# A change to a kernel

A Trainium2 kernel in raw Bass. Each change is traced through the code before it is run; then its result is given, and at the end why.

## The inputs

The reference program's inputs, by name, type and shape:

~~~text
L0_attn_hidden_states: float32 [32, 256, 128]
L0_attn_Wq: float32 [128, 128]
L0_attn_bq: float32 [128]
L0_attn_Wk: float32 [128, 128]
L0_attn_bk: float32 [128]
L0_attn_Wv: float32 [128, 128]
L0_attn_bv: float32 [128]
L0_attn_rel_bias: float32 [32, 16]
L0_ffn_w_up: float32 [512, 128]
L0_ffn_w_down: float32 [128, 512]
L1_attn_w_attn: float32 [128, 384]
L1_attn_b_attn: float32 [384]
L1_attn_w_proj: float32 [128, 128]
L1_attn_b_proj: float32 [128]
L1_ffn_Wr: float32 [128, 8]
L1_ffn_W1: float32 [8, 128, 512]
L1_ffn_b1: float32 [8, 512]
L1_ffn_W2: float32 [8, 512, 128]
L1_ffn_b2: float32 [8, 128]
L2_attn_W_in: float32 [512, 128]
L2_attn_conv_w: float32 [256, 1, 4]
L2_attn_conv_b: float32 [256]
L2_attn_W_x: float32 [96, 256]
L2_attn_W_dt: float32 [256, 64]
L2_attn_b_dt: float32 [256]
L2_attn_log_A: float32 [256, 16]
L2_attn_D_param: float32 [256]
L2_attn_W_out: float32 [128, 256]
L2_attn_ln_w: float32 [128]
L2_attn_ln_b: float32 [128]
L2_ffn_router_weight: float32 [32, 128]
L2_ffn_e_score_bias: float32 [32]
L2_ffn_gate_up_proj: float32 [32, 128, 128]
L2_ffn_down_proj: float32 [32, 128, 64]
L2_ffn_shared_gate_w: float32 [128, 128]
L2_ffn_shared_up_w: float32 [128, 128]
L2_ffn_shared_down_w: float32 [128, 128]
L3_attn_Wz: float32 [128, 128]
L3_attn_bz: float32 [128]
L3_attn_Wh: float32 [128, 128]
L3_attn_bh: float32 [128]
L3_attn_swish_beta: float32 []
L3_attn_ln_gamma: float32 [128]
L3_attn_ln_beta: float32 [128]
L3_ffn_U1: float32 [128, 32]
L3_ffn_V1: float32 [32, 512]
L3_ffn_b1: float32 [512]
L3_ffn_U2: float32 [512, 32]
L3_ffn_V2: float32 [32, 128]
L3_ffn_b2: float32 [128]
~~~

## The kernel

This version passes the check below. Parts that the changes do not touch are left out, as marked.

~~~python
import math
from contextlib import ExitStack
import numpy as np
import concourse.bass as bass
from concourse import mybir
F32 = mybir.dt.float32
BF16 = mybir.dt.bfloat16
HOST_BF16 = mybir.dt.np(BF16)
ALU = mybir.AluOpType
ACT = mybir.ActivationFunctionType
AX = mybir.AxisListType
P = 128
B, S, D = 32, 256, 128
# ... lines 14 to 17 left out
def wait(eng, sem, value):
    if not isinstance(value, int) or value > 0:
        eng.wait_ge(sem, value)
# ... lines 21 to 105 left out
def attention(nc, res, name, w, causal, held):
# ... lines 107 to 110 left out
    BAND = 160
    FIRST = 8
    K0Q, K1Q = S, (P if causal else S)
    with ExitStack() as ctx:
# ... lines 115 to 137 left out
        SA = [sc.ps(f"SA{i}", [P, 2 * S]) for i in range(2)]
# ... lines 139 to 174 left out
        else:
# ... lines 176 to 179 left out
            bias = BiasSetup(nc, sc, w, bmax, bexp, BAND, [Sx[0], Sx[1], SA[0]], probs)
        def pair(bank, wd):
            return bank[:, 0:2 * wd].rearrange("p (u q) -> p u q", u=2)
        with nc.Block() as block:
            @block.sync
            def _(sp):
# ... lines 186 to 188 left out
                def constants(k, sem):
# ... lines 190 to 193 left out
                    sp.wait_ge(bias.crows_stored, NPART * 16)
                    sp.dma_start(Qp[k][CROW:CROW + 6], bias.crows).then_inc(sem, 16)
# ... lines 196 to 206 left out
                def step(b, k, a, x_, m, c, p):
# ... lines 208 to 231 left out
                    if not causal and b == -3:
                        bias.store(sp)
# ... lines 234 to 291 left out
            def _(act):
                if not causal:
                    bias.load(act)
# ... lines 295 to 298 left out
                    bias.copy_lines(act)
# ... lines 300 to 317 left out
                def split(bb):
# ... lines 319 to 321 left out
                    nc.scalar.activation(qk32[:, 0:S], TURN[:, 0:S], ACT.Identity, bias=bqs[:], scale=scale)\
                        .then_inc(s["qk_ev"], 1)
                    nc.scalar.activation(qk32[:, S:2 * S], TURN[:, S:2 * S], ACT.Identity, bias=bqk[:, 1:2])\
# ... lines 325 to 332 left out
                def step(b, k, a, x_, m, c, p):
                    for j in range(8):
                        if c:
# ... lines 336 to 338 left out
                            nc.scalar.activation(probs[:, at:at + 2, 0:K0Q], pair(SA[j % 2], K0Q), ACT.Exp)\
                                .then_inc(s["ea_done"], 1)
                            wait(act, s["sb_mm"], 8 * b + j + 1)
                            nc.scalar.activation(probs[:, at:at + 2, K0Q:K0Q + K1Q], pair(SB, K1Q), ACT.Exp)\
# ... lines 343 to 363 left out
                    if not causal and b == -2:
# ... lines 365 to 367 left out
                        bias.place(act)
                run_steps(act, step)
            @block.vector
            def _(v):
# ... lines 372 to 449 left out
                def step(b, k, a, x_, m, c, p):
# ... lines 451 to 458 left out
                    if not causal and b == -3:
                        bias.split(v)
# ... lines 461 to 520 left out
            def _(pe):
                if not causal:
                    bias.look_up(pe)
# ... lines 524 to 589 left out
                uses = {"T": (3, "xt_ready", 1), "K": (3, "qk_ev", 2), "Y": (-1, "yt_ev", 1),
                        "M": (1, "mrow_ready", 1), "V": (3, "v_ready", 2), "R": (-1, "pr_done", 1)}
                order = [u for u in uses if causal or u not in "YR"]
                def claim(use, b):
                    at = order.index(use)
                    for n, u in enumerate(order):
                        off, sem, times = uses[u]
                        done = b + off + (1 if n < at else 0)
                        wait(pe, s[sem], times * max(0, min(done, B)) + (1 if u == "R" else 0))
                def step(b, k, a, x_, m, c, p):
# ... lines 600 to 605 left out
                    for j in range(8):
# ... lines 607 to 612 left out
                        if m and j == LATE + 1:
                            wait(pe, s["mp_ready"], b + 2)
                            claim("M", b)
# ... lines 616 to 620 left out
                        if causal and p and j == 4:
                            wait(pe, s["cseq"], 3 * 4 * b)
                            claim("Y", b)
# ... lines 624 to 626 left out
                        if causal and p and j == 7:
                            wait(pe, s["yt_ev"], b)
                            wait(pe, s["bplaced"], NPART * 16)
                            claim("R", b)
# ... lines 631 to 636 left out
                        if b == -2 and j == LATE:
                            pe.wait_ge(s["consts"], (BUF if causal else 6) * 16)
                            if not causal:
                                pe.wait_ge(bias.placed, 16)
# ... lines 641 to 646 left out
                        if not causal and b == -1 and j == LATE:
                            pe.wait_ge(s["thr_ready"], 2)
                            pe.wait_ge(bias.band_placed, NPART * 16)
# ... lines 650 to 661 left out
                        if a and j == 5:
                            claim("V", b)
# ... lines 664 to 671 left out
                        if a and j == 0:
                            wait(pe, s["xn_ready"], 2 * bb + 2)
                            claim("T", b)
# ... lines 675 to 677 left out
                        if a and j == 1:
                            wait(pe, s["xt_ready"], bb + 1)
                            claim("K", b)
# ... lines 681 to 695 left out
        self.NPART, self.N = NPART, N = 3, 512
# ... lines 697 to 711 left out
        NPART, N, lparts = self.NPART, self.N, self.lparts
# ... lines 713 to 718 left out
        N = self.N
# ... lines 720 to 731 left out
        N, line = self.N, self.line
# ... lines 733 to 736 left out
        N, line, lrest, lparts, seq = self.N, self.line, self.lrest, self.lparts, self.seq
# ... lines 738 to 778 left out
def ternary_ffn(nc, res, name):
    x, ident = res["x"], res["ident"]
    C = 4
    norm_factors(nc, res, name + "n", then="rms")
    with ExitStack() as ctx:
# ... lines 784 to 793 left out
        U = [sc.ps(f"U{i}", [P, GT]) for i in range(3)]
# ... lines 795 to 842 left out
        def _(act):
            def step(g, k, on):
# ... lines 845 to 848 left out
                if on(1):
                    wait(act, sq_done, C * g)
                    wait(act, down_mm, g)
                    for c in range(C):
                        n = C * (g + 1) + c
                        wait(act, up_mm, n + 1)
                        nc.scalar.activation(hT[(k + 1) % 2][:, c], U[(C * (k + 1) + c) % 2][:],
# ... lines 856 to 858 left out
        def _(pe):
            def step(g, k, on):
# ... lines 861 to 866 left out
                if on(1):
                    wait(pe, xt_ready, g + 2)
                    for c in range(C):
                        n = C * (g + 1) + c
                        wait(pe, gelu, n - 1)
                        nc.tensor.matmul(U[(C * (k + 1) + c) % 2][:], wu[:, c], xnT[(k + 1) % 2][:],
# ... lines 873 to 891 left out
    def load(sp, only=None):
# ... lines 893 to 903 left out
def routed_weights(nc, res, w):
    return held_weights(nc, res, "routed", {"wr": [P, 32], "bias": [P, G, 32], "fresh": [P, G, 32],
                                            "wg": [P, 17, P], "wu": [P, 17, P],
                                            "wd": [P, 17, P]}, w)
def state_weights(nc, res, w):
    half, vec = [P, 2, P], [P, 2]
    return held_weights(nc, res, "state", {"win": [P, 4, P], "cw": [P, 4, 2 * P], "la": [P, 2, 16], "cbias": vec,
                                           "bdt": vec, "dpar": vec, "lnw": [P, 1], "lnb": [P, 1], "wdl": half,
                                           "wbc": half, "wdt": half, "wout": half, "sel": ([P, 32, P], BF16)}, w)
def lowrank_ffn(nc, res, name, out):
    x, ident = res["x"], res["ident"]
    C, R = 4, 32
# ... lines 916 to 918 left out
    with ExitStack() as ctx:
# ... lines 920 to 925 left out
        U = [sc.ps(f"U{c}", [P, GT]) for c in range(C)]
# ... lines 927 to 965 left out
        def _(act):
            act.wait_ge(loaded, LOADS)
            def step(g, k, on):
# ... lines 969 to 972 left out
                if on(1):
                    wait(act, up_mm, g + 2)
                    wait(act, q_mm, g)
                    for c in range(C):
                        nc.scalar.activation(hT[(k + 1) % 2][:, c], U[c][:], ACT.Gelu_apprx_tanh,
                                             bias=b1[:, c:c + 1]).then_inc(gelu, 1)
            straight(act, step, GROUPS, 3)
        @block.tensor
        def _(pe):
            pe.wait_ge(loaded, LOADS)
            def step(g, k, on):
                if on(1):
                    wait(pe, p_ready, g + 2)
                    wait(pe, gelu, C * (g + 1))
                    for c in range(C):
                        r = slice(R * c, R * c + R)
                        last = nc.tensor.matmul(U[c][:], v1[r, :], pT[r, :], start=True, stop=True)
# ... lines 990 to 1013 left out
def min_gru(nc, res, name, load_next):
# ... lines 1015 to 1017 left out
    with ExitStack() as ctx:
# ... lines 1019 to 1024 left out
        keep, gate = ([sc.sb(f"{n}{i}", [P, GT]) for i in range(2)] for n in ("keep", "gate"))
# ... lines 1026 to 1041 left out
        def _(act):
            act.wait_ge(nb, 3)
            def step(g, k, on):
# ... lines 1045 to 1051 left out
                if on(2):
                    wait(act, z_mm, g + 3)
                    wait(act, y_ready, g + 1)
                    nc.scalar.activation(keep[k][:], Z[k][:], ACT.Sigmoid, bias=nbz[:], scale=-1.0).then_inc(gates, 1)
                    nc.scalar.activation(gate[k][:], Z[k][:], ACT.Sigmoid, bias=bz[:]).then_inc(gates, 1)
                if on(0):
                    wait(act, nmr_ready, g + 1)
                    wait(act, yg_ready, 2 * g - 1)
                    for t in range(G):
                        nc.scalar.activation(yn[:, t], Y[k][:, t], ACT.Identity, bias=nmr[:, t:t + 1],
                                             scale=root[:, t:t + 1]).then_inc(yn_ready, 1)
                if on(3):
                    b = g + 3
                    wait(act, xn_used, b - 1)
                    for t in range(G):
                        at = b * G + t
                        nc.scalar.activation(xn[b % 2][:, t], x[:, at], ACT.Identity, bias=shift[:, at:at + 1],
# ... lines 1069 to 1087 left out
        def _(v):
# ... lines 1089 to 1094 left out
            def step(g, k, on):
                if on(1):
# ... lines 1097 to 1100 left out
                    nc.vector.scalar_tensor_tensor(out=new[:], in0=HH[j][:], scalar=bh[:], in1=gate[j][:],
# ... lines 1102 to 1150 left out
def expert_choice(nc, res, name, w, load_next):
    x, ident = res["x"], res["ident"]
    E, C = 8, 4
    N = TILES * P
# ... lines 1155 to 1164 left out
    with ExitStack() as outer:
# ... lines 1166 to 1183 left out
        with ExitStack() as ctx:
# ... lines 1185 to 1199 left out
            U = [sc.ps(f"U{i}", [P, GT]) for i in range(2)]
# ... lines 1201 to 1306 left out
            def _(act):
# ... lines 1308 to 1311 left out
                def gelus(n):
                    e = n // QUARTERS
                    wait(act, down_mm, n - 1)
                    for c in range(C):
                        act.wait_ge(up_mm, n * C + c + 1)
                        nc.scalar.activation(hT[n % 2][:, c], U[c % 2][:], ACT.Gelu,
                                             bias=b1[:, e, c:c + 1]).then_inc(gelu, 1)
# ... lines 1319 to 1324 left out
            def _(pe):
# ... lines 1326 to 1340 left out
                def up(n):
                    e = n // QUARTERS
                    pe.wait_ge(xt_ready, n + 1)
                    for c in range(C):
                        wait(pe, gelu, n * C + c - 1)
                        nc.tensor.matmul(U[c % 2][:], w1[:, e, c * P:c * P + P], xnT[n % 2][:],
# ... lines 1347 to 1377 left out
def router_scores(nc, res, so, name, w, wts, E, loads, late_loads, keep):
    x, ident = res["x"], res["ident"]
    with ExitStack() as ctx:
# ... lines 1381 to 1403 left out
        def _(act):
# ... lines 1405 to 1411 left out
            nc.scalar.activation(wts[:], wts[:], ACT.Exp).then_inc(exped, 1)
# ... lines 1413 to 1458 left out
        same, before, tcol, loaded = held
# ... lines 1460 to 1559 left out
    before = same & (r[:, None] < r[None, :])
# ... lines 1561 to 1563 left out
def routed_experts(nc, res, name, load_next):
# ... lines 1565 to 1568 left out
    with ExitStack() as ctx:
        sc = Scope(nc, ctx, name)
        held, loaded, LOADS = res["routed"]
        wr, bias, fresh, wg, wu, wd = (held[n] for n in "wr bias fresh wg wu wd".split())
# ... lines 1573 to 1620 left out
        def _(v):
# ... lines 1622 to 1639 left out
            def router_b(b):
# ... lines 1641 to 1644 left out
                then(b, nc.vector.tensor_tensor(cor[:], e[:], bias[:], ALU.add))
# ... lines 1646 to 1702 left out
        def _(act):
# ... lines 1704 to 1707 left out
            def exps(b):
                wait(act, s["exp_in"], b + 1)
                nc.scalar.activation(e[:], e[:], ACT.Exp).then_inc(s["exped"], 1)
# ... lines 1711 to 1714 left out
            def silus(g, j, q):
# ... lines 1716 to 1718 left out
                nc.scalar.activation(sg[k][:], GB[k][:], ACT.Silu).then_inc(s["silu"], 1)
# ... lines 1720 to 1759 left out
                nc.tensor.matmul(GB[k][:], wg[:, q], xnT[j][:], start=True, stop=True).then_inc(s["g_mm"], 1)
                wait(pe, s["mul_done"], n - 1)
                nc.tensor.matmul(UB[k][:], wu[:, q], xnT[j][:], start=True, stop=True).then_inc(s["u_mm"], 1)
            turn(0)
            logits(0, 0)
            turn_weights(0)
            up(0, 0, 0)
            def step(g, j, q, more, nxt):
                n, k = g * NQ + q, (j + q) % 2
                if more:
                    if q == 1:
                        turn(g + 1)
                    if q == 3:
                        logits(g + 1, 1 - j)
                    if q == 11:
                        turn_weights(g + 1)
                if nxt:
                    up(*nxt)
                if q == 0:
                    wait(pe, s["added"], g - 1)
                    nc.tensor.matmul(OUT[j][:].rearrange("p t d -> p (t d)"), zero[:, 0:P], zero[:], start=True, stop=False)
                wait(pe, s["mul_done"], n + 1)
                for t in range(G):
                    last = nc.tensor.matmul(OUT[j][:, t], hm[k][:, t * P:t * P + P], wd[:, q], start=False,
                                            stop=(q == NQ - 1 and t == G - 1))
                last.then_inc(s["down_mm"], 1)
            by_group(pe, step, GROUPS, NQ)
def routed_constants():
    fresh = np.ones((P, G, 32), np.float32)
    fresh[:, :, 0] = 0.0
    return {"fresh": fresh}
def state_space(nc, res, name, load_next):
    x, ident = res["x"], res["ident"]
    NB, N, CH = GT // S, 16, 2
    with ExitStack() as ctx:
        sc = Scope(nc, ctx, name)
        held, loaded, LOADS = res["state"]
        win, wk, wdl, wbc, wdt, wout = (held[n] for n in "win cw wdl wbc wdt wout".split())
        cbias, bdt, dpar, lnw, lnb, la, sel = (held[n] for n in "cbias bdt dpar lnw lnb la sel".split())
        A = sc.sb("A", [P, CH, N])
        shift, grow, lower = (sc.sb(n, [P, TILES]) for n in ("shift", "grow", "lower"))
        tmp, dif, var = (sc.sb(n, [P, TILES]) for n in ("tmp", "dif", "var"))
        PADW = S + 3
        xn = sc.sb("xn", [P, G, D])
        xnp = sc.sb("xnp", [P, NB, PADW])
        u = [sc.sb(f"u{i}", [P, CH, GT]) for i in range(2)]
        sz = [sc.sb(f"sz{i}", [P, CH, GT]) for i in range(2)]
        dtA = [sc.sb(f"dtA{i}", [P, CH, GT]) for i in range(2)]
        dtu = [sc.sb(f"dtu{i}", [P, CH, GT]) for i in range(2)]
        et, least = sc.sb("et", [P, CH, GT]), sc.sb("least", [P, 1])
        dtl, bf, br = sc.sb("dtl", [P, GT]), sc.sb("bf", [P, GT]), sc.sb("br", [P, GT])
        bc = [sc.sb(f"bc{i}", [P, GT], BF16) for i in range(2)]
        Q = 4
        inp = [sc.sb(f"inp{i}", [P, CH, GT]) for i in range(Q)]
        Bs = [sc.sb(f"Bs{i}", [P, GT]) for i in range(Q)]
# ... lines 1815 to 1821 stand in the diff
        Y = [sc.ps(f"Y{c}", [P, GT]) for c in range(CH)]
        CC = sc.ps("CC", [P, GT])
        M = sc.ps("M", [P, GT])
        brows = nc.dram_tensor(name + "_brows", [2, 2 * N, GT], F32, kind="Internal").ap()
        names = ("set_up seta part var_ready root_ready factored xn_ready f_mm m_read u_ready sz_ready pseq rest_copied bc_ready capped ln_done dt_done dtu_done "
# ... lines 1827 to 1834 stand in the diff
        def by_vector(m):
            return m // N * (N - len(MOVED)) + sum(n not in MOVED for n in range(m % N + 1))
        def by_pool(m):
            return m // N * len(MOVED) + sum(n in MOVED for n in range(m % N + 1))
        def wait_product(eng, m):
            if m >= 0 and m % N in MOVED:
                wait(eng, s["mulC_pool"], by_pool(m))
            elif m >= 0:
                wait(eng, s["mulC"], by_vector(m))
        @block.sync
        def _(sp):
            def step(g, k, on):
# ... lines 1847 to 1854 stand in the diff
                            wait(sp, s["b_out"], 16 * (g + 2))
                        kk, nn = (k, n + 3) if n < N - 3 else ((k + 1) % 2, n + 3 - N)
                        wait(sp, s["mulB"], g * N + (n + 3) + 1 - Q)
                        sp.dma_start(Bs[nn % Q][:], bass.AP(brows.tensor, (kk * 2 * N + nn) * GT, [[0, P], [1, GT]]))\
                            .then_inc(b_in[nn % Q], 16)
                    if on(1) and n == N - 2:
                        wait(sp, s["mulC_pool"], len(MOVED) * (g + 1))
                        for i, nn in enumerate(MOVED):
                            sp.dma_start(Cs[i][:], bass.AP(brows.tensor, ((k + 1) % 2 * 2 * N + N + nn) * GT,
                                                           [[0, P], [1, GT]])).then_inc(s["c_in"], 16)
            straight(sp, step, GROUPS, 1, back=1)
# ... lines 1866 to 1880 stand in the diff
                wait(pool, b_in[n % Q], 16 * (m // Q + 1))
                wait(pool, s["dtu_done"], m // N + 1)
                wait(pool, s["scanned"], m + 1 - Q)
                nc.gpsimd.tensor_tensor(inp[n % Q][:], dtu[k][:], Bs[n % Q][:].unsqueeze(1).to_broadcast([P, CH, GT]),
                                        ALU.mult).then_inc(s["mulB"], 1)
            def cap(b):
                wait(pool, s["m_read"], U * b + ET_AT)
                nc.gpsimd.tensor_scalar(et[:], et[:], CAP, 0.0, ALU.min, ALU.max).then_inc(s["capped"], 1)
            def mulC(m, n):
                wait(pool, s["c_in"], 16 * len(MOVED) * (m // N + 1))
                wait(pool, s["scanned"], m + 1)
                wait(pool, s["y_mm"], CH * (m + 1 - Q))
                C = Cs[MOVED.index(n)][:].unsqueeze(1).to_broadcast([P, CH, GT])
                nc.gpsimd.tensor_tensor(hc[n % Q][:], h[n % 2][:], C, ALU.mult).then_inc(s["mulC_pool"], 1)
            def steps(b, j):
                wait(pool, s["dt_done"], b + 1)
                nc.gpsimd.tensor_tensor(dtu[j][:], dtA[j][:], u[j][:], ALU.mult).then_inc(s["dtu_done"], 1)
                wait(pool, s["dtu_done"], b + 1)
                nc.gpsimd.memset(dtA[j][:].rearrange("p c (b s) -> p (c b) s", b=NB)[:, :, 0:1], 1e25)\
                    .then_inc(s["dt_ready"], 1)
            def step(g, k, on):
                for n in range(N):
                    if n < N - 2 and on(0):
# ... lines 1904 to 1917 stand in the diff
        @block.scalar
        def _(act):
            act.wait_ge(loaded, LOADS)
            nc.scalar.activation(A[:], la[:], ACT.Exp).then_inc(s["seta"], 1)
            def root(i, lo, hi):
                wait(act, s["var_ready"], i)
                nc.scalar.activation(tmp[:, lo:hi], var[:, lo:hi], ACT.Sqrt).then_inc(s["root_ready"], 1)
            def first():
                root(1, 0, G)
                root(2, 0, G)
                wait(act, s["factored"], 3)
                for t in range(G):
                    nc.scalar.activation(xn[:, t], x[:, t], ACT.Identity, bias=shift[:, t:t + 1],
                                         scale=res["rstd2"][:, t:t + 1]).then_inc(s["xn_ready"], 1)
                wait(act, s["f_mm"], 1)
                wait(act, s["set_up"], 1)
                nc.scalar.activation(xnp[:, :, 3:PADW], M[:].rearrange("p (b s) -> p b s", b=NB), ACT.Identity,
                                     bias=lnb[:], scale=lnw[:]).then_inc(s["m_read"], 1)
                root(3, G, TILES)
                wait(act, s["f_mm"], 2)
                nc.scalar.activation(u[0][:, 0], Y[0][:], ACT.Identity, bias=cbias[:, 0:1]).then_inc(s["m_read"], 1)
                root(4, G, TILES)
                wait(act, s["f_mm"], 3)
                nc.scalar.activation(u[0][:, 1], Y[1][:], ACT.Identity, bias=cbias[:, 1:2]).then_inc(s["m_read"], 1)
                wait(act, s["m_read"], 3)
                nc.scalar.activation(u[0][:], u[0][:], ACT.Silu).then_inc(s["u_ready"], 1)
                wait(act, s["f_mm"], 4)
                nc.scalar.activation(dtl[:], CC[:], ACT.Copy).then_inc(s["m_read"], 1)
                for c, bank in ((0, M), (1, Y[0])):
                    wait(act, s["f_mm"], 5 + c)
                    nc.scalar.activation(et[:, c], bank[:], ACT.Exp, bias=bdt[:, c:c + 1]).then_inc(s["m_read"], 1)
                wait(act, s["f_mm"], 7)
                nc.scalar.activation(bf[:], Y[1][:], ACT.Copy)
                nc.scalar.activation(bc[0][:], Y[1][:], ACT.Copy).then_inc(s["m_read"], 1)
                wait(act, s["capped"], 1)
                nc.scalar.activation(et[:], et[:], ACT.Ln, bias=1.0).then_inc(s["ln_done"], 1)
                wait(act, s["ln_done"], 1)
                nc.scalar.activation(dtA[0][:], et[:], ACT.Identity, bias=least[:]).then_inc(s["dt_done"], 1)
                wait(act, s["pseq"], 0 + 1)
                nc.scalar.activation(bc[0][64:P], br[64:P], ACT.Copy).then_inc(s["rest_copied"], 1)
# ... lines 1958 to 1966 stand in the diff
                    wait(act, s["f_mm"], U * (b - 1) + 1)
                    if b == 1:
                        wait(act, s["factored"], 6)
                    for t in range(G):
                        at = b * G + t
                        nc.scalar.activation(xn[:, t], x[:, at], ACT.Identity, bias=shift[:, at:at + 1],
                                             scale=res["rstd2"][:, at:at + 1]).then_inc(s["xn_ready"], 1)
                if n == 1:
                    wait(act, s["f_mm"], U * b + 1)
                    nc.scalar.activation(xnp[:, :, 3:PADW], M[:].rearrange("p (b s) -> p b s", b=NB), ACT.Identity,
                                         bias=lnb[:], scale=lnw[:]).then_inc(s["m_read"], 1)
                if n in (3, 5):
                    c = (n - 3) // 2
                    wait(act, s["y_read"], CH * g)
                    wait(act, s["f_mm"], U * b + 2 + c)
                    nc.scalar.activation(u[j][:, c], M[:], ACT.Identity, bias=cbias[:, c:c + 1]).then_inc(s["m_read"], 1)
                if n == 6:
                    wait(act, s["m_read"], U * b + 3)
                    nc.scalar.activation(u[j][:], u[j][:], ACT.Silu).then_inc(s["u_ready"], 1)
# ... lines 1986 to 2003 stand in the diff
                    wait(act, s["scanned"], N * (b - 1))
                    nc.scalar.activation(dtA[j][:], et[:], ACT.Identity, bias=least[:]).then_inc(s["dt_done"], 1)
                if n in (11, 12):
                    c = n - 11
# ... lines 2008 to 2019 stand in the diff
                    nc.scalar.activation(x[:, at], x[:, at], ACT.Identity, bias=lower[:, at:at + 1],
                                         scale=grow[:, at:at + 1]).then_inc(s["grown"], 1)
            def decay(m, n, k):
                wait(act, s["scanned"], m - 1)
                if m == 1:
                    wait(act, s["m_read"], U)
                for c in range(CH):
                    nc.scalar.activation(dA[m % 2][:, c], dtA[k][:, c], ACT.Exp, scale=A[:, c, n:n + 1])\
                        .then_inc(s["dA_done"], 1)
            def step(g, k, on):
                if g < 0:
                    first()
                for n in range(N):
                    if n < N - 2 and on(0):
                        decay(g * N + (n + 2), n + 2, k)
                    if n >= N - 2 and on(1):
                        if n == N - 2:
                            wait(act, s["dt_ready"], g + 2)
# ... lines 2038 to 2045 stand in the diff
        @block.vector
        def _(v):
            stats, mean, rstd, rstd2 = res["stats"], res["mean"], res["rstd"], res["rstd2"]
            nc.vector.memset(least[:], DT_MIN)
            nc.vector.memset(xnp[:], 0.0).then_inc(s["set_up"], 1)
            v.wait_ge(loaded, LOADS)
            for c in range(CH):
                nc.vector.tensor_scalar(diag[:, c], ident[:], dpar[:, c:c + 1], None, ALU.mult)
            for c in range(CH):
                for t in range(4):
                    last = nc.vector.tensor_tensor(wk[:, t, c * P:c * P + P], win[:, c], wk[:, t, c * P:c * P + P], ALU.mult)
            last.then_inc(s["set_up"], 1)
            v.wait_ge(s["seta"], 1)
            nc.vector.tensor_scalar(A[:], A[:], -1.0, None, ALU.mult).then_inc(s["set_up"], 1)
            done = [0]
            def then(ins):
                done[0] += 1
                ins.then_inc(s["part"], 1)
                v.wait_ge(s["part"], done[0])
            def factors(i, lo, hi):
                r = slice(lo, hi)
                me, ce, mo, co = (stats[:, r, j] for j in (1, 2, 4, 5))
                nc.vector.tensor_tensor(tmp[:, r], me, mo, ALU.add)
                nc.vector.tensor_tensor(dif[:, r], me, mo, ALU.subtract)
                then(nc.vector.tensor_tensor(var[:, r], ce, co, ALU.add))
                nc.vector.tensor_scalar(mean[:, r], tmp[:, r], 0.5, None, ALU.mult)
                then(nc.vector.scalar_tensor_tensor(out=dif[:, r], in0=dif[:, r], scalar=0.25, in1=dif[:, r],
                                                    op0=ALU.mult, op1=ALU.mult))
                then(nc.vector.scalar_tensor_tensor(out=dif[:, r], in0=var[:, r], scalar=1.0 / D, in1=dif[:, r],
                                                    op0=ALU.mult, op1=ALU.add))
                nc.vector.tensor_scalar(var[:, r], dif[:, r], EPS, None, ALU.add).then_inc(s["var_ready"], 1)
                v.wait_ge(s["root_ready"], 2 * i + 1)
                then(nc.vector.reciprocal(rstd[:, r], tmp[:, r]))
                then(nc.vector.tensor_tensor(var[:, r], rstd[:, r], rstd[:, r], ALU.mult))
                then(nc.vector.tensor_tensor(dif[:, r], dif[:, r], var[:, r], ALU.mult))
                nc.vector.tensor_scalar(var[:, r], dif[:, r], EPS, None, ALU.add).then_inc(s["var_ready"], 1)
                nc.vector.scalar_tensor_tensor(out=lower[:, r], in0=mean[:, r], scalar=-1.0, in1=rstd[:, r],
                                               op0=ALU.mult, op1=ALU.mult).then_inc(s["factored"], 1)
                nc.vector.tensor_scalar(grow[:, r], rstd[:, r], 1.0, None, ALU.add).then_inc(s["factored"], 1)
                v.wait_ge(s["root_ready"], 2 * i + 2)
                then(nc.vector.reciprocal(dif[:, r], tmp[:, r]))
                then(nc.vector.tensor_tensor(rstd2[:, r], dif[:, r], rstd[:, r], ALU.mult))
                nc.vector.scalar_tensor_tensor(out=shift[:, r], in0=mean[:, r], scalar=-1.0, in1=rstd2[:, r],
                                               op0=ALU.mult, op1=ALU.mult).then_inc(s["factored"], 1)
            for part, (lo, hi, back) in enumerate(res["back"]):
                v.wait_ge(back, 16)
                for t in range(lo, hi):
                    last = nc.vector.bn_stats(stats[:, t, :], x[:, t, :])
                then(last)
                if part == 0:
# ... lines 2096 to 2102 stand in the diff
                nc.vector.tensor_tensor(dtu[0][:], dtA[0][:], u[0][:], ALU.mult).then_inc(s["dtu_done"], 1)
                wait(v, s["dtu_done"], 1)
                nc.vector.memset(dtA[0][:].rearrange("p c (b s) -> p (c b) s", b=NB)[:, :, 0:1], 1e25)\
                    .then_inc(s["dt_ready"], 1)
            def finish(g, k, n):
                xs = x[:, g * G:g * G + G, :]
                if n == 0:
                    wait(v, s["y_mm"], (g + 1) * N * CH)
                    wait(v, s["out_mm"], g)
                    wait(v, s["sz_ready"], g + 1)
                    for c in range(CH):
                        nc.vector.tensor_tensor(yy[:, c], Y[c][:], sz[k][:, c], ALU.mult).then_inc(s["y_read"], 1)
                if n == N:
                    wait(v, s["out_mm"], g + 1)
                    wait(v, s["grown"], G * (g + 1))
                    nc.vector.tensor_tensor(xs, xs, M[:].rearrange("p (t d) -> p t d", t=G), ALU.add)\
                        .then_inc(s["summed"], 1)
                    wait(v, s["summed"], g + 1)
                    row_stats(nc, res, g)
            def step(g, k, on):
                if on(0):
                    wait(v, s["dt_ready"], g + 1)
                for n in range(N):
                    m = g * N + n
                    if on(0):
                        wait(v, s["mulB"], m + 1)
                        wait(v, s["dA_done"], CH * (m + 1))
                        wait_product(v, m - 2)
                        nc.vector.tensor_tensor_scan(h[n % 2][:].rearrange("p c q -> p (c q)"),
                                                     dA[m % 2][:].rearrange("p c q -> p (c q)"),
                                                     inp[n % Q][:].rearrange("p c q -> p (c q)"), 0.0,
                                                     ALU.mult, ALU.add).then_inc(s["scanned"], 1)
                    if on(-2) and n == 0:
                        finish(g - 2, k, N)
                    if on(-1):
                        finish(g - 1, (k + 1) % 2, n)
                    if on(0) and n not in MOVED:
                        wait(v, s["cc_mm"], by_vector(m))
                        wait(v, s["scanned"], m + 1)
                        wait(v, s["y_mm"], CH * (m + 1 - Q))
                        nc.vector.tensor_tensor(hc[n % Q][:], h[n % 2][:], CC[:].unsqueeze(1).to_broadcast([P, CH, GT]),
                                                ALU.mult).then_inc(s["mulC"], 1)
            first()
            straight(v, step, GROUPS, 0, back=1)
            finish(GROUPS - 1, (GROUPS - 1) % 2, N)
        @block.tensor
        def _(pe):
            pe.wait_ge(loaded, LOADS)
            def first():
                wait(pe, s["xn_ready"], G)
                for t in range(G):
                    last = nc.tensor.transpose(M[:, t * P:t * P + P], xn[:, t], ident[:])
                last.then_inc(s["f_mm"], 1)
                wait(pe, s["set_up"], 2)
                wait(pe, s["m_read"], 1)
                for c in range(CH):
                    for t in range(4):
                        last = nc.tensor.matmul(Y[c][:].rearrange("p (b s) -> p b s", b=NB), wk[:, t, c * P:c * P + P],
                                                xnp[:, :, t:t + S], start=(t == 0), stop=(t == 3))
                    last.then_inc(s["f_mm"], 1)
                wait(pe, s["u_ready"], 1)
                for c in range(CH):
                    last = nc.tensor.matmul(CC[:], wdl[:, c], u[0][:, c], start=(c == 0), stop=(c == CH - 1))
                last.then_inc(s["f_mm"], 1)
                wait(pe, s["m_read"], 4)
                for c, bank in ((0, M), (1, Y[0])):
                    nc.tensor.matmul(bank[:], wdt[:, c], dtl[:], start=True, stop=True).then_inc(s["f_mm"], 1)
                for c in range(CH):
                    last = nc.tensor.matmul(Y[1][:], wbc[:, c], u[0][:, c], start=(c == 0), stop=(c == CH - 1))
                last.then_inc(s["f_mm"], 1)
                wait(pe, s["m_read"], 5)
                for c, bank in ((0, M[:]), (1, dA[1][:, 1])):
                    nc.tensor.matmul(bank.rearrange("p (b s) -> p b s", b=NB), win[:, CH + c], xnp[:, :, 3:PADW],
                                     start=True, stop=True).then_inc(s["f_mm"], 1)
            def claim(b, i):
                if i == 0:
                    wait(pe, s["summed"], b - 2)
                wait(pe, s["m_read"], U * b + i)
            def front(g, k, n):
                b, j = g + 1, (k + 1) % 2
                if n == 1:
                    wait(pe, s["xn_ready"], G * (b + 1))
                    claim(b, 0)
                    for t in range(G):
                        last = nc.tensor.transpose(M[:, t * P:t * P + P], xn[:, t], ident[:])
                    last.then_inc(s["f_mm"], 1)
                if n in (2, 3, 4, 5):
                    c, half = divmod(n - 2, 2)
                    if not half:
                        claim(b, 1 + c)
                    out = M[:].rearrange("p (b s) -> p b s", b=NB)
                    for t in (2 * half, 2 * half + 1):
                        last = nc.tensor.matmul(out, wk[:, t, c * P:c * P + P], xnp[:, :, t:t + S],
# ... lines 2196 to 2211 stand in the diff
                    claim(b, 7 + c)
                    out = M[:].rearrange("p (b s) -> p b s", b=NB)
                    nc.tensor.matmul(out, win[:, CH + c], xnp[:, :, 3:PADW], start=True, stop=True)\
                        .then_inc(s["f_mm"], 1)
            def spread_C(m, n, k):
                wait(pe, s["mulC"], by_vector(m) - 1)
                nc.tensor.matmul(CC[:], sel[:, N + n], bc[k][:], start=True, stop=True).then_inc(s["cc_mm"], 1)
            def step(g, k, on):
                if g < 0:
                    first()
                for n in range(N):
                    if on(0) and n < N - 1 and n + 1 not in MOVED:
# ... lines 2224 to 2230 stand in the diff
                        wait(pe, s["y_read"], CH * g)
                        if on(1):
                            wait(pe, s["m_read"], U * (g + 1) + 9)
                        for t in range(G):
                            for c in range(CH):
                                last = nc.tensor.matmul(M[:, t * P:t * P + P], yy[:, c, t * P:t * P + P],
                                                        wout[:, c], start=(c == 0), stop=(c == CH - 1))
# ... lines 2238 to 2244 stand in the diff
                                nc.tensor.matmul(Y[c][:], diag[:, c], u[k][:, c], start=True, stop=False)
                        wait_product(pe, g * N + n)
                        for c in range(CH):
                            nc.tensor.matmul(Y[c][:], ident[:], hc[n % Q][:, c], start=False, stop=(n == N - 1))\
                                .then_inc(s["y_mm"], 1)
            straight(pe, step, GROUPS, 1, back=1)
def state_constants():
    sel = np.zeros((P, 32, P), HOST_BF16)
    for r in (*range(32), *range(64, P)):
        sel[r, r % 32] = 1.0
    return {"bsel": sel}
def program(nc, a, out):
    with ExitStack() as ctx:
        sc = Scope(nc, ctx, "g")
        res = {"x": sc.sb("x", [P, TILES, D]), "stats": sc.sb("stats", [P, TILES, 6]),
               "mean": sc.sb("mean", [P, TILES]), "rstd": sc.sb("rstd", [P, TILES]), "rstd2": sc.sb("rstd2", [P, TILES]),
               "ident": sc.sb("ident", [P, P]), "identb": sc.sb("identb", [P, P], BF16),
               "ones": sc.sb("ones", [P, P]),
               "ident_in": a["c_ident"], "identb_in": a["c_identb"], "out": out}
        res["scope"] = sc
        with ExitStack() as first:
            res["held"] = attention_buffers(nc, first, a)
            for stage in (l0_attn, l0_ffn, l1_attn):
                stage(nc, res, a)
        for stage in (l1_ffn, l2_attn, l2_ffn, l3_attn, l3_ffn):
            stage(nc, res, a)
def l0_attn(nc, res, a):
    attention(nc, res, "a0", {"x": a["x"], "wqkv": a["L0_qkv"], "bqk": a["L0_bqk"], "bv": a["L0_bv"],
                              "rel": a["L0_attn_rel_bias"], "hot": a["c_hot"], "flip": a["c_flip"],
                              "krows": a["c_krows"], "up": a["L0_up"], "down": a["L0_down"]}, False, res["held"])
def l1_attn(nc, res, a):
    norm_factors(nc, res, "n2")
    attention(nc, res, "a2", {"zrows": a["c_zrows"]}, True, res["held"])
def l0_ffn(nc, res, a):
    ternary_ffn(nc, res, "f1")
def l3_ffn(nc, res, a):
    lowrank_ffn(nc, res, "f7", res["out"])
def l1_ffn(nc, res, a):
    w = {n: a["L2_" + n] for n in "win cw wdl wbc wdt wout cbias bdt dpar lnw lnb la".split()}
    load_next = state_weights(nc, res, {**w, "sel": a["c_bsel"]})
    expert_choice(nc, res, "f3", {"wr": a["L1_ffn_Wr"], "w1": a["L1_w1"], "b1": a["L1_b1"], "w2": a["L1_w2"],
                                  "b2": a["L1_b2"], **{n: a["c_" + n] for n in "same before iota slot tcol".split()}}, load_next)
def l3_attn(nc, res, a):
    load_next = lowrank_weights(nc, res, {n: a["L3_" + n] for n in ("u1", "v1", "u2", "v2", "b1", "b2")})
    min_gru(nc, res, "a6", load_next)
def l2_attn(nc, res, a):
    w = {n: a["L2f_" + n] for n in "wr bias wg wu wd".split()}
    load_next = routed_weights(nc, res, {**w, "fresh": a["c_fresh"]})
    state_space(nc, res, "a4", load_next)
def l2_ffn(nc, res, a):
    load_next = gru_weights(nc, res, {"wz": a["L3_attn_Wz"], "wh": a["L3_attn_Wh"], "bz": a["L3_bz"], "bh": a["L3_bh"],
                                      "swish": a["L3_swish"], "gamma": a["L3_gamma"], "beta": a["L3_beta"]})
    routed_experts(nc, res, "f5", load_next)
def padded(a, rows, cols):
# ... lines 2299 to 2301 left out
def layout(i):
# ... lines 2303 to 2353 left out
    for n, part, shared in (("wg", 0, "gate"), ("wu", 1, "up")):
# ... lines 2355 to 2374 left out
~~~

## The check

Each version is built for the chip and then run in the instruction-level simulator with its race detector on. The run must end, and the outputs must be finite and agree with the reference within bounds. A version can fail by a data race, a semaphore race, a deadlock, NaN or inf, wrong values, a read of memory that it has not written, or a refusal by the build. The simulator fills memory that was never written with NaN and refuses most reads of bytes that still belong to an earlier tile. The race detector takes semaphore waits and drains, with what follows from them, as order. Queue order serves between TensorE's matmuls and transposes, except in the row-tile case below; on another engine it does not order a compute instruction's write after an earlier compute instruction's read, whatever the distance. It also counts as data races, when nothing orders them, two engines on one PSUM bank and 32-partition quadrant, reads included; two matmuls from different row tiles of one tiling mode into one bank and quadrant; and two Pool instructions in which different Q7 cores both read or both write the same 16 partitions, the cores being counted from each operand's start partition. A wait on an engine's compute instruction covers its earlier compute instructions. Most reads of SBUF or PSUM bytes last written under another tensor's name are refused, padding included.

## Change 1, to the kernel above

~~~diff
--- before.py
+++ after.py
@@ -1815,7 +1815,7 @@
         h = [sc.sb(f"h{i}", [P, CH, GT]) for i in range(2)]
         hc = [sc.sb(f"hc{i}", [P, CH, GT]) for i in range(Q)]
         yy = sc.sb("yy", [P, CH, GT])
-        MOVED = (2, 5)
+        MOVED = (0, 6)
         Cs = [sc.sb(f"Cs{i}", [P, GT]) for i in range(len(MOVED))]
         diag = sc.sb("diag", [P, CH, P])
         dA = [sc.ps(f"dA{i}", [P, CH, GT]) for i in range(2)]
@@ -1827,8 +1827,7 @@
                  "dt_ready b_out cc_mm dA_done mulB scanned mulC c_in mulC_pool y_mm y_read out_mm grown summed").split()
         s = {n: sc.sem(n) for n in names}
         block = ctx.enter_context(nc.Block())
-        U, BF_AT, ET_AT = 9, 5, 7
-        BF_FIRST, ET_FIRST = 7, 6
+        U, BF_AT, ET_AT = 9, 7, 6
         b_in = [sc.sem(f"b_in{i}") for i in range(Q)]
         DT_MIN, DT_MAX = 0.001, 0.1
         CAP = math.expm1(DT_MAX - DT_MIN)
@@ -1847,8 +1846,8 @@
                 if 1 <= g <= 6:
                     load_next(sp, g - 1)
                 for n in range(N):
-                    if on(1) and n == 9:
-                        wait(sp, s["m_read"], U * (g + 1) + (BF_AT if g >= 0 else BF_FIRST))
+                    if on(1) and n == 11:
+                        wait(sp, s["m_read"], U * (g + 1) + BF_AT)
                         sp.dma_start(brows[(k + 1) % 2], bf[0:2 * N, :]).then_inc(s["b_out"], 16)
                     if on(0) if n < N - 3 else on(1):
                         if n == N - 3:
@@ -1866,15 +1865,16 @@
         @block.gpsimd
         def _(pool):
             def rest_of_rows(b, j):
-                wait(pool, s["m_read"], U * b + (BF_AT if b else BF_FIRST))
+                wait(pool, s["m_read"], U * b + BF_AT)
                 wait(pool, s["rest_copied"], b)
-                wait(pool, s["mulB"], N * (b - 1) + 13)
+                wait(pool, s["mulB"], N * (b - 1) + 14)
+                wait(pool, s["capped"], b + 1 if b else 0)
                 nc.gpsimd.tensor_tensor(br[64:P], bf[64:P], bc[j][64:P], ALU.subtract).then_inc(s["pseq"], 1)
                 wait(pool, s["pseq"], b + 1)
             def last_rows(b, j):
                 wait(pool, s["rest_copied"], b + 1)
-                wait(pool, s["mulB"], N * (b - 1) + 15)
-                wait(pool, s["capped"], b + 1 if b else 0)
+                wait(pool, s["mulB"], N * (b - 1) + 16)
+                wait(pool, s["dt_ready"], b + 1 if b else 0)
                 nc.gpsimd.tensor_tensor(bc[j][96:P], br[96:P], bc[j][96:P], ALU.subtract).then_inc(s["bc_ready"], 1)
                 wait(pool, s["bc_ready"], b + 1)
             def mulB(m, n, k):
@@ -1904,14 +1904,14 @@
                         mulB(g * N + (n + 2), n + 2, k)
                     if n - 1 in MOVED and on(0):
                         mulC(g * N + n - 1, n - 1)
-                    if on(1) and n == 10:
+                    if on(1) and n == 10 and g >= 0:
+                        cap(g + 1)
+                    if on(1) and n == 11:
                         rest_of_rows(g + 1, (k + 1) % 2)
-                    if on(1) and n == 12:
+                    if on(1) and n == 12 and g >= 0:
+                        steps(g + 1, (k + 1) % 2)
+                    if on(1) and n == 13:
                         last_rows(g + 1, (k + 1) % 2)
-                    if on(1) and n == 11 and g >= 0:
-                        cap(g + 1)
-                    if on(1) and n == 13 and g >= 0:
-                        steps(g + 1, (k + 1) % 2)
                     if n >= N - 2 and on(1):
                         mulB(g * N + (n + 2), n + 2 - N, (k + 1) % 2)
             straight(pool, step, GROUPS, 1, back=1)
@@ -1958,9 +1958,9 @@
                 for c, bank in ((0, M[:]), (1, dA[1][:, 1])):
                     wait(act, s["f_mm"], 8 + c)
                     nc.scalar.activation(sz[0][:, c], bank, ACT.Copy).then_inc(s["m_read"], 1)
-            def first_gate():
-                wait(act, s["m_read"], U)
-                nc.scalar.activation(sz[0][:], sz[0][:], ACT.Silu).then_inc(s["sz_ready"], 1)
+            def gate(g, k):
+                wait(act, s["m_read"], U * (g + 1))
+                nc.scalar.activation(sz[k][:], sz[k][:], ACT.Silu).then_inc(s["sz_ready"], 1)
             def front(g, k, n):
                 b, j = g + 1, (k + 1) % 2
                 if n == 0:
@@ -1986,18 +1986,18 @@
                 if n == 7:
                     wait(act, s["f_mm"], U * b + 4)
                     nc.scalar.activation(dtl[:], M[:], ACT.Copy).then_inc(s["m_read"], 1)
-                if n == 8:
-                    wait(act, s["f_mm"], U * b + 5)
+                if n in (8, 9):
+                    c = n - 8
+                    wait(act, s["f_mm"], U * b + 5 + c)
+                    wait(act, s["dt_done"], b)
+                    nc.scalar.activation(et[:, c], M[:], ACT.Exp, bias=bdt[:, c:c + 1]).then_inc(s["m_read"], 1)
+                if n == 10:
+                    wait(act, s["f_mm"], U * b + 7)
                     wait(act, s["bc_ready"], b)
                     wait(act, s["b_out"], 16 * b)
                     nc.scalar.activation(bf[:], M[:], ACT.Copy)
                     nc.scalar.activation(bc[j][:], M[:], ACT.Copy).then_inc(s["m_read"], 1)
-                if n in (9, 10):
-                    c = n - 9
-                    wait(act, s["f_mm"], U * b + 6 + c)
-                    wait(act, s["dt_done"], b)
-                    nc.scalar.activation(et[:, c], M[:], ACT.Exp, bias=bdt[:, c:c + 1]).then_inc(s["m_read"], 1)
-                if n == 12:
+                if n == 11:
                     wait(act, s["capped"], b + 1)
                     nc.scalar.activation(et[:], et[:], ACT.Ln, bias=1.0).then_inc(s["ln_done"], 1)
                     wait(act, s["ln_done"], b + 1)
@@ -2008,12 +2008,9 @@
                     wait(act, s["y_read"], CH * g)
                     wait(act, s["f_mm"], U * b + 8 + c)
                     nc.scalar.activation(sz[j][:, c], M[:], ACT.Copy).then_inc(s["m_read"], 1)
-                if n == 11:
+                if n == 12:
                     wait(act, s["pseq"], b + 1)
                     nc.scalar.activation(bc[j][64:P], br[64:P], ACT.Copy).then_inc(s["rest_copied"], 1)
-                if n == 13:
-                    wait(act, s["m_read"], U * b + 9)
-                    nc.scalar.activation(sz[j][:], sz[j][:], ACT.Silu).then_inc(s["sz_ready"], 1)
             def grow_rows(g):
                 for t in range(G):
                     at = g * G + t
@@ -2038,8 +2035,8 @@
                         decay(g * N + (n + 2), n + 2 - N, (k + 1) % 2)
                     if on(1) and g >= 0:
                         front(g, k, n)
-                    if g == 0 and n == 1:
-                        first_gate()
+                    if on(0) and n == 6:
+                        gate(g, k)
                     if on(-1) and n == 2:
                         grow_rows(g - 1)
             straight(act, step, GROUPS, 1, back=1)
@@ -2096,7 +2093,7 @@
                     factors(0, 0, G)
             factors(1, G, TILES)
             def first():
-                wait(v, s["m_read"], ET_FIRST)
+                wait(v, s["m_read"], ET_AT)
                 nc.vector.tensor_scalar(et[:], et[:], CAP, 0.0, ALU.min, ALU.max).then_inc(s["capped"], 1)
                 wait(v, s["dt_done"], 1)
                 wait(v, s["u_ready"], 1)
@@ -2196,16 +2193,16 @@
                                                 start=(t == 0), stop=(t == 3))
                     if half:
                         last.then_inc(s["f_mm"], 1)
-                if n in (7, 8):
-                    i, wt = ((3, wdl), (4, wbc))[n - 7]
+                if n in (7, 10):
+                    i, wt = (3, wdl) if n == 7 else (6, wbc)
                     wait(pe, s["u_ready"], b + 1)
                     claim(b, i)
                     for c in range(CH):
                         last = nc.tensor.matmul(M[:], wt[:, c], u[j][:, c], start=(c == 0), stop=(c == CH - 1))
                     last.then_inc(s["f_mm"], 1)
-                if n in (9, 10):
-                    c = n - 9
-                    claim(b, 5 + c)
+                if n in (8, 9):
+                    c = n - 8
+                    claim(b, 4 + c)
                     nc.tensor.matmul(M[:], wdt[:, c], dtl[:], start=True, stop=True).then_inc(s["f_mm"], 1)
                 if n in (11, 12):
                     c = n - 11
@@ -2224,7 +2221,8 @@
                         spread_C(g * N + (n + 1), n + 1, k)
                     if on(1) and n == N - 1:
                         wait(pe, s["bc_ready"], g + 2)
-                        spread_C(g * N + N, 0, (k + 1) % 2)
+                        if 0 not in MOVED:
+                            spread_C(g * N + N, 0, (k + 1) % 2)
                     if on(1) and g >= 0:
                         front(g, k, n)
                     if on(-1) and n == 13:
@@ -2238,7 +2236,7 @@
                         last.then_inc(s["out_mm"], 1)
                     if on(0):
                         if n == 0 and g == 0:
-                            wait(pe, s["m_read"], BF_FIRST)
+                            wait(pe, s["m_read"], BF_AT)
                         if n == 0:
                             wait(pe, s["y_read"], CH * g)
                             for c in range(CH):
~~~

### Trace

1. Hunks in order, all inside `state_space`:
   - `MOVED` goes from (2, 5) to (0, 6): products on Pool, `Cs`, `hc`, `by_pool`, `by_vector`.
   - `U, BF_AT, ET_AT = 9, 7, 6`; the two `_FIRST` names go.
   - SP stores `bf` to `brows` at n == 11 instead of 9.
   - Pool `rest_of_rows` waits `mulB` +14 and `capped`; `last_rows` waits `mulB` +16 and `dt_ready`.
   - Pool order becomes cap 10, rest 11, steps 12, last 13.
   - ACT: `gate(g, k)` replaces `first_gate` and the n == 13 Silu. `et` moves to n = 8, 9, `bf`/`bc` to 10, Ln/dtA to 11, the `br` copy to 12.
   - DVE `first` uses `ET_AT`.
   - PE: `wdt` at 8, 9 (claims 4, 5) and `wbc` at 10 (claim 6), all in bank M. `spread_C` of product 0 is conditional. `BF_AT` guards the first Y matmul.

2. Removed names. `BF_FIRST` was used by SP, `rest_of_rows` and PE; `ET_FIRST` by DVE `first`. Each printed use is replaced. `first_gate()` had one call, now `gate(g, k)`.

3. Numbering of `m_read` and `f_mm`. `first()` on ACT increments as xnp 1, u 2 and 3, dtl 4, et 5 and 6, bf/bc 7, sz 8 and 9. The new `front` gives n=1:1, n=3,5:2,3, n=7:4, n=8,9:5,6, n=10:7, n=11,12:8,9. PE `f_mm` follows: n=1:1, n=3,5:2,3, n=7:4, n=8,9:5,6, n=10:7, n=11,12:8,9. For b=1, PE n=10 does `claim(b, 6)`, so `m_read` >= 15, which is the second `et` read of M. `wdt` claims 13 and 14; 13 is also the write of `dtl`. The last two claim 16 and 17. Every M write follows the preceding read, so no bank conflict appears.

4. Product counts. `by_vector` with (0, 6): m=0 gives 0, m=1 gives 1, m=5 gives 5, m=7 gives 6, m=15 gives 14, m=17 gives 15. PE spreads 1..5 and 7..15, which is 14 a group. `spread_C(1)` waits `mulC` >= 0; at g=1 it waits 14, the product of m=15 that last read CC. `spread_C(7)` waits 5, product 5. DVE product 7 waits `cc_mm` 6, exactly that spread. `by_pool` gives 1 for m=0, 2 for m=6, 3 for m=16, 4 for m=22. The counts close.

5. Could the first spread overwrite CC before ACT has copied `dtl` from it? It now runs at g=0, n=0. PE in `first` has waited `m_read` 4 and 5, and the copy is the fourth. The wait for `bc_ready` at n == N - 1 stays outside the new `if`, so bc[k] is complete too.

6. Buffers around the moved products. Pool `mulC(0)` runs at n=1 after `mulB(3)`, waiting `scanned` 1. Scan 2 overwrites h[0] and waits `mulC_pool` 1; scan 8 waits 2. Product 4 on DVE writes hc[0] after `y_mm` 2, and that matmul waited for the Pool product. Product 6 writes hc[2] after `y_mm` 6, i.e. y(2). Product 16 writes hc[0] after `y_mm` 26, i.e. y(12). These close WAR and WAW across engines.

7. `Cs` for n=0 must arrive before the next group's n=1. SP issues both loads at n=14 of the previous trip after `mulC_pool` 2(g+1), which Pool reaches at n=7. Pool waits `c_in` 32(g+1), the full total of both DMAs, so partial completions cannot pass. Before them SP waited `b_out` 16(g+2) at n=13, so `brows` holds the new data. The overwrite of a half in trip g follows the old C reads, covered by `mulC_pool` 2g at trip g-1, and the old B reads, covered by `mulB` waits.

8. Pool neighbours whose cores are offset. `rest_of_rows` starts at partition 64. In trip g=0 (b=1) at n=11, `mulB(13)` has just been issued, count 14, and N*(b-1)+14 = 14. That covers the earlier cap and `mulC`; `capped` 2 is also waited. It ends by waiting `pseq` 2 before `mulB(14)`. At n=13 `mulB(15)` makes count 16, and `last_rows` waits 16, which covers both instructions of `steps`; it then waits `bc_ready` before `mulB(16)`. Any core overlap is ordered. At b=0 neither `mulB` nor cap precedes in this stage, so the zero waits leave nothing exposed.

9. Deadlock in trip g=0. Pool n=10 needs `m_read` 15 from ACT n=9, which needs `f_mm` 15 from PE n=9, which needs product 9 for `spread_C(10)`; its `mulB(9)` is at Pool n=7 and its decay at ACT n=7. ACT n=10 needs `f_mm` 16, PE n=10, and that needs product 10, `mulB(10)` at Pool n=8. ACT n=11 needs `capped` 2, Pool n=10. ACT n=12 first takes `f_mm` 18, with `spread_C(13)` needing product 12 and `mulB(12)` at Pool n=10. It then needs `pseq` 2 from Pool n=11, which needs `m_read` 16, ACT n=10. Pool n=12 needs `dt_done` 2, ACT n=11. Pool n=13 needs `rest_copied` 2, ACT n=12.

10. SP in that chain: at n=11 it waits `m_read` 16 before loading Bs(14), used by Pool n=12. ACT n=10 needs nothing from Pool n=12; its `b_out` 16 is the earlier store. Decay at ACT n=14 waits `dt_ready` 2, Pool n=12. PE n=15 waits `bc_ready` 2, Pool n=13. PE n=0 of the next trip waits for Pool product 16, whose inputs need no later PE work. No cycle.

11. Gate. At ACT n=6 of trip 0 it waits 9, own work from `first`. At g=1 it waits 18, the `sz` copy of trip 0, n=12. DVE `finish(g-1)` in trip g waits `sz_ready` g, given in trip g-1 at n=6. The last group is covered by `on(0)`. Overwrite of sz[j] at n=11, 12 waits `y_read` 2g, the last reader. One Silu per group, neither missed nor doubled.

12. Moved writes on ACT. `et` waits `dt_done` b, the previous reader. bf waits `bc_ready` b and `b_out` 16b. bc[j] was last read by spreads two groups back, before `f_mm` U*b+7 on the PE queue. dtA[j] waits `scanned` 16(b-1), after every old decay's consumer; the old Pool reads and memset precede that. `steps` overwrites dtu[j] on Pool after `mulB(14)` waited `scanned` 16g+11, past all its old readers. br is rewritten after `rest_copied` b, and Pool's own read of it ended at `bc_ready` b.

13. First-trip Y banks: `wait(pe, s["m_read"], BF_AT)` is 7 as before, after the reads of Y[0] at 6 and Y[1] at 7. DVE `first` waits 6, both `et` halves. No new tile is added; `Cs` still has two entries.

14. Forecast: nothing found fails. The riskiest new access is Pool's product 0 at the group boundary, over h[0], hc[0] and freshly loaded Cs[0]; `wait_product(v, m - 2)`, the `y_mm` wait and the `c_in` total close it. The offset-partition Pool writes are closed by the exact 14 and 16 counts. A pass is expected.

Verdict before the run: it passes the check (chance of passing: 91 in 100).

### Result

The version passed the check. It also gave the right result on a Trainium2 chip.

## Why change 1 passed

A near version failed with a data race:

~~~text
PsumBankConflict: PSUM bank conflict (core 0): DVE READ(a4_CC) and the earlier PE WRITE(a4_CC) both use PSUM bank 6, partitions 0-31, and nothing orders them: the earlier instruction is PE instruction #11251 and engine DVE is only synchronized with PE instructions through #11250.
Prior Instruction I-38020 :  PE Matmult out=[dt.float32@a4_CC_set:[[512, 128], [1, 512]]] in=[dt.bfloat16@a4_bc0_set:[[512, 128], [1, 512]], dt.bfloat16@g_state_sel_set+2176:[[4096, 128], [1, 128]]] start_tensor_calc=True stop_tensor_calc=True tile_size=(128, 128) tile_position=(0, 0)  update:S[a4_cc_mm]++1
[cut]
~~~

From that version to this one:

~~~diff
--- before.py
+++ after.py
@@ -2222,5 +2222,6 @@
                     if on(1) and n == N - 1:
                         wait(pe, s["bc_ready"], g + 2)
-                        spread_C(g * N + N, 0, (k + 1) % 2)
+                        if 0 not in MOVED:
+                            spread_C(g * N + N, 0, (k + 1) % 2)
                     if on(1) and g >= 0:
                         front(g, k, n)
~~~

The fragile place is the CC bank once product 0 moves to Pool. `spread_C` raises `cc_mm` for each spread, and DVE waits `by_vector(m)`, which skips moved products: with (0, 6), product 1 waits for `cc_mm` 1. `if 0 not in MOVED:` keeps the two counts equal, so value 1 means the spread of product 1.

The near version still issued `spread_C(g * N + N, 0, (k + 1) % 2)` in the first trip, where `by_vector(0) - 1` asks for no wait. That stray spread made `cc_mm` 1, so DVE could read CC for product 1 while PE was writing it. The message fits. Its `sel` offset 2176 is 17 × 128, so `N + n` is 17 and n is 1, read from `bc0`. DVE was synchronized through #11250, likely the stray spread, but not #11251. The message does not print the DVE instruction; product 1 of group 0 is likely.

At the next boundary (g=0, n=15) the stray would also wait only for `mulC` 13 while product 15, the 14th, might still be reading CC (not run). With (2, 5) the same call stood unguarded, but product 0 was DVE's and was counted.

The deciding rule is the semaphore count in the code. The PSUM page says that such a read and write on one bank and quadrant also collide on the chip.

The trace in hindsight. The forecast was right. Step 4 decided it: 14 spreads a group, with `cc_mm` 6 meaning exactly the spread of product 7. Step 5 adds that the first spread now runs at g=0, n=0, and that the `bc_ready` wait stays outside the new `if`. Neither step spelled out what the unguarded call would do, and step 14 ranked Pool's product 0 over `h[0]`, `hc[0]` and `Cs[0]` as riskiest instead.

The pass settles the doubts on deadlock in steps 9 and 10 and on Pool overlap in step 8 for the simulator; the separate chip run gave the right result.

To carry over. When work items move to another engine, check that the producer skips exactly the items that the consumer's count skips, the prologue and group boundary included; one uncounted increment lets the consumer start one item early.
